# A change to a kernel

A Trainium2 kernel in raw Bass. Each change is traced through the code before it is run; then its result is given, and at the end why.

## The inputs

From the reference program:

~~~python
kernel_name = 'mk_gnn_resnorm_d2_gnn_r64_e0b596'
~~~

The reference program's inputs, by name, type and shape:

~~~text
x: float32 [100000, 32]
src: int32 [25000]
dst: int32 [25000]
edge_attr_16: float32 [25000, 16]
L0_gnn_drone_feat: float32 [64, 16]
L0_gnn_node_W: float32 [64, 32]
L0_gnn_node_b: float32 [64]
L0_gnn_drone_W: float32 [64, 16]
L0_gnn_drone_b: float32 [64]
L0_gnn_convW0: float32 [256, 64]
L0_gnn_att_src0: float32 [4, 64]
L0_gnn_att_dst0: float32 [4, 64]
L0_gnn_convb0: float32 [64]
L0_gnn_ln_g0: float32 [64]
L0_gnn_ln_b0: float32 [64]
L0_gnn_convW1: float32 [256, 64]
L0_gnn_att_src1: float32 [4, 64]
L0_gnn_att_dst1: float32 [4, 64]
L0_gnn_convb1: float32 [64]
L0_gnn_ln_g1: float32 [64]
L0_gnn_ln_b1: float32 [64]
L0_gnn_out_W: float32 [32, 64]
L0_gnn_out_b: float32 [32]
L1_gnn_W_bond: float32 [16, 1024]
L1_gnn_b_bond: float32 [1024]
L1_gnn_W_ih: float32 [96, 32]
L1_gnn_W_hh: float32 [96, 32]
L1_gnn_b_ih: float32 [96]
L1_gnn_b_hh: float32 [96]
~~~

## The kernel

This version passes the check below. Parts that the changes do not touch are left out, as marked.

~~~python
import numpy as np
import concourse.bass as bass
from concourse import mybir
from contextlib import ExitStack
F32 = mybir.dt.float32
I32 = mybir.dt.int32
ALU = mybir.AluOpType
ACT = mybir.ActivationFunctionType
AX = mybir.AxisListType
P = 128
N_NODES, N_EDGES = 100000, 25000
XF, HF, HEADS, BONDF, STEPS = 32, 64, 4, 16, 4
T = -(-N_EDGES // P)
# ... lines 14 to 17 left out
BT = 28
EB = T // BT
QB = BT // 4
PAY = 2 + BONDF
SORT_T, HEAD = 256, 64
MID, LIFT, IDX_BITS = N_NODES // 2, 256, 15
FAR = float(np.finfo(np.float32).max)
EPS = 1e-5
BIG = 1e30
PARTS = [(0, 512), (512, 384)]
# ... lines 28 to 33 stand in the diff
K_JUNK = K_EDGE + T
K_END = K_JUNK + T
W_H0A, W_H0B = 0, P
W_XW = [2 * P, 2 * P + 512]
W_IH = W_XW[1] + 512
W_HH = W_IH + 3 * P
W_COL = W_HH + 3 * P
(C_NODEB, C_DRONEB, C_OUTB, C_BIHR, C_BIHZ, C_BIHN, C_BHHR, C_BHHZ, C_BHHN) = range(9)
C_CONVB, C_G, C_B = [9, 12], [10, 13], [11, 14]
N_COL = 15
W_END = W_COL + N_COL
# ... lines 45 to 49 left out
V_DF = V_DW + P
V_END = V_DF + 1
D_WC = [0, P]
D_OA, D_OB = 2 * P, 3 * P
D_RS, D_RD = [4 * P, 4 * P + 24], [4 * P + 48, 4 * P + 72]
# ... lines 55 to 63 stand in the diff
        def sem(name):
            return ctx.enter_context(nc.semaphore(name))
        def dram(name, shape, dt):
            return nc.dram_tensor(name, shape, dt, kind="Internal").ap()
        lists = dram("lists", (2, HEAD + P * SORT_T), F32)
# ... lines 69 to 74 left out
        ht_dram = [dram(f"ht_dram{l}", (EB, P, QB * 512), F32) for l in range(2)]
        h1d_dram = dram("h1d_dram", (EB, P, QB * 256), F32)
        xs_dram = dram("xs_dram", (P, T * XF), F32)
        xt_dram = dram("xt_dram", (EB, P, QB * 256), F32)
# ... lines 79 to 81 left out
        wt = sb("wt", W_END)
        dv = sb("dv", D_END)
        r1 = sb("r1", T * HF)
        r2 = sb("r2", T * HF)
        r3 = sb("r3", 2 * QB * 512)
        stage = sb("stage", 2 * BT * HF)
        l12 = sb("l12", 12 * T)
# ... lines 89 to 91 left out
        ps = ctx.enter_context(nc.psum_tensor("ps", [P, 8, 512], F32))
        def k(c, n=P):
            return kc[:, c:c + n]
        ident = k(K_ID)
        def col(c):
            return wt[:, W_COL + c:W_COL + c + 1]
        def dcol(c):
            return dv[:, c:c + 1]
# ... lines 100 to 113 left out
        def barrier(eng, who, clear=()):
            ends[who] += 1
            eng.drain().then_inc(phase_ended, 1)
            if who == "sp":
# ... lines 118 to 120 left out
                eng.sem_inc(phase_begins, 1)
            else:
                eng.wait_ge(phase_begins, ends[who])
        def phase_sems(phase, names):
            return [nc.alloc_semaphore(name=f"{phase}_{n}") for n in names.split()]
        def phase_over(sems):
            for s in sems:
                nc.release_semaphore(s)
        def loop(eng, n, body):
            with eng.Fori(0, n // 2) as i:
                body(2 * i, i, 0)
                body(2 * i + 1, i, 1)
            body(n - 1, n // 2, 0)
# ... lines 134 to 142 left out
        x_in, h1_in, agg_in = sem("x_in"), sem("h1_in"), sem("agg_in")
# ... lines 144 to 149 left out
        prep_pe, prep_dve = sem("prep_pe"), sem("prep_dve")
        sentinel_ready = sem("sentinel_ready")
        fl, fl_pe = sem("fl"), sem("fl_pe")
        tl_d, tl_p = sem("tl_d"), sem("tl_p")
        sx, sx_act = sem("sx"), sem("sx_act")
# ... lines 155 to 160 stand in the diff
            sp.dma_start(wt[:], weights).then_inc(ld, 16)
            sp.dma_start(pw, prep).then_inc(ld, 16)
            sp.dma_start(src_t, src.rearrange("(p t) -> p t", t=T)).then_inc(ld_keys, 16)
            sp.dma_start(dst_t, dst.rearrange("(p t) -> p t", t=T)).then_inc(ld_keys, 16)
            sp.dma_start(pay_s[:, :, 2:PAY], attr.rearrange("(p t) c -> p t c", t=T)).then_inc(ld_pay, 16)
# ... lines 166 to 170 left out
        def prep_dve_(dve):
# ... lines 172 to 175 left out
            v.memset(dcol(D_EPS), EPS)
            dve.wait_ge(ld, 48)
            dve.wait_ge(prep_pe, 1)
            v.tensor_tensor(dcol(D_C0), ps[:, 0, 0:1], col(C_NODEB), ALU.add).then_inc(prep_dve, 1)
            dve.wait_ge(prep_dve, 1)
            v.tensor_tensor(dcol(D_C0), dcol(D_C0), col(C_DRONEB), ALU.add)
            for l in range(2):
                v.tensor_single_scalar(dv[:, D_WC[l]:D_WC[l] + P], ps[:, 1 + l, 0:P], 1.0 / HEADS, ALU.mult)
                v.tensor_copy(dv[:, D_RS[l]:D_RS[l] + 24], ps[:, 1 + l, 128:152])
# ... lines 185 to 197 stand in the diff
            mm(ps[:, 0, 0:1], pw[:, V_DW:V_DW + P], pw[:, V_DF:V_DF + 1], start=True, stop=True)
            for l in range(2):
                wh = [pw[:, V_WH[l] + h * P:V_WH[l] + (h + 1) * P] for h in range(HEADS)]
                for h in range(HEADS):
                    mm(ps[:, 1 + l, 0:P], wh[h], k(K_C64), start=h == 0, stop=h == HEADS - 1)
# ... lines 203 to 206 left out
                    mm(ps[:, 1 + l, 152:176], wh[h], pw[:, V_AD1[l] + 24 * h:V_AD1[l] + 24 * h + 24],
                       start=h == 0, stop=False)
                    mm(ps[:, 1 + l, 152:176], wh[h], pw[:, V_AD2[l] + 24 * h:V_AD2[l] + 24 * h + 24],
                       start=False, stop=h == HEADS - 1)
# ... lines 211 to 217 stand in the diff
        W = 2 * SORT_T
        pair = [r3[:, 2 * T + i * W:2 * T + (i + 1) * W] for i in range(2)]
        turn_sign = r3[:, 2 * T + 2 * W:2 * T + 2 * W + 7 * P].rearrange("p (k c) -> p k c", k=7)
        lay_f, lay_i = (r3[:, 3072 + i * 512:3584 + i * 512] for i in range(2))
        lay_i = lay_i.bitcast(I32)
        lay_g, lay_h = (r3[:, 4096 + i * 512:4608 + i * 512].bitcast(I32) for i in range(2))
        odd = r3[:, 5120:5121]
# ... lines 225 to 231 left out
        def sort_start(dve):
# ... lines 233 to 238 left out
            dve.sem_inc(pay_ready, 1)
# ... lines 240 to 244 left out
            chain_dv(dve, v.tensor_single_scalar(keyf, keyf, float(MID), ALU.subtract))
# ... lines 246 to 265 left out
        def sort_dve(dve):
# ... lines 267 to 277 left out
            def turn(sign):
                dve.sem_inc(s_turn, 1)
# ... lines 280 to 300 left out
            dve.sem_inc(lists_sorted, 1)
            dve.sem_inc(s_turn, 1)
# ... lines 303 to 335 left out
        dense_sems = phase_sems("dn", "in0 in1 sh0 sh1 sx0 sx1 tr xt hm h0 z2 s2 v2 l2 r2 f2 a2 h1 z3 s3 t1 t1e v3 l3 r3 f3 a3 "
# ... lines 337 to 340 left out
        phase_over(dense_sems)
        off = [0]
# ... lines 343 to 355 left out
        h2b, sq2, sq3, rs2, rs3 = wides[6:11]
# ... lines 357 to 362 left out
        def blk(ap, b):
            return ap[bass.ds(b, 1)].rearrange("o p f -> (o p) f")
# ... lines 365 to 368 left out
        class At:
# ... lines 370 to 375 left out
            def half(self, d):
# ... lines 377 to 394 left out
        def dense_sp(sp):
            def load(at_, d):
                sp.dma_start(xr[at_.ring(d, 2)], blk(x_blk, at_.block(d))).then_inc(n_in[at_.ring(d, 2)], 16)
            def body(at_):
                if at_.has(3):
                    after(sp, n_tr, at_, 1)
                    load(at_, 3)
                if at_.has(-2):
                    after(sp, n_t1e, at_, -2)
                    sp.dma_start(blk(h1_blk, at_.block(-2)), h1o[at_.ring(-2, 2)]).then_inc(n_sh[at_.ring(-2, 2)], 16)
                if at_.has(-4):
                    after(sp, n_t5e, at_, -4)
                    sp.dma_start(blk(x1_blk, at_.block(-4)), x1o[at_.ring(-4, 2)]).then_inc(n_sx[at_.ring(-4, 2)], 16)
            load(At(0, 0), 0)
            load(At(0, 0), 1)
# ... lines 410 to 413 left out
        def dense_pe(pe):
            mm, tr = nc.tensor.matmul, nc.tensor.transpose
            def body(at_):
                def split(first, weight, data, done):
                    for h in range(2):
                        m = mm(ps[:, first + h, :], weight[h] if isinstance(weight, tuple) else weight,
                               data[:, h * 512:(h + 1) * 512] if data.shape[1] > 512 else data, start=True, stop=True)
                    m.then_inc(done, 1)
                if at_.has(-1):
                    after(pe, n_h0, at_, -1)
                    after(pe, n_f2, at_, -2)
                    split(0, dv[:, D_WC[0]:D_WC[0] + P], hb[at_.ring(-1, 2)], n_z2)
                if at_.has(0):
                    after(pe, n_xt, at_, 0)
                    after(pe, n_t5e, at_, -4)
                    split(6, (wt[:, W_H0A:W_H0A + P], wt[:, W_H0B:W_H0B + P]), xt_b[at_.ring(0, 4)], n_hm)
# ... lines 430 to 436 stand in the diff
                    split(2, dv[:, D_WC[1]:D_WC[1] + P], h1b[at_.ring(-2, 2)], n_z3)
                if at_.has(-3):
                    after(pe, n_h2, at_, -3)
                    after(pe, n_h0, at_, 0)
                    mm(ps[:, 6, :], k(K_C32), xt_b[at_.ring(-3, 4)], start=True, stop=False)
                    mm(ps[:, 6, :], dv[:, D_OA:D_OA + P], h2b[:, 0:512], start=False, stop=False)
                    mm(ps[:, 6, :], dv[:, D_OB:D_OB + P], h2b[:, 512:1024], start=False, stop=True).then_inc(n_x1, 1)
                if at_.has(-2):
                    after(pe, n_l2, at_, -1)
                    for j in range(8):
                        t = tr(ps[:, 4 + j // 4, j % 4 * P:(j % 4 + 1) * P],
                               h1b[at_.ring(-2, 2)][:, j * P:(j + 1) * P], ident)
                    t.then_inc(n_t1, 1)
                if at_.has(-3):
                    after(pe, n_s4, at_, -3)
                    mm(ps[:, 7, :], dv[:, D_J32:D_J32 + P], sq4, start=True, stop=True).then_inc(n_v4, 1)
# ... lines 453 to 459 stand in the diff
                    after(pe, n_l4, at_, -3)
                    for j in range(4):
                        t = tr(ps[:, 7, j * P:(j + 1) * P], xr[at_.ring(1, 2)][:, j * P:(j + 1) * P], ident)
                    t.then_inc(n_tr, 1)
                if at_.has(-3):
                    after(pe, n_f4, at_, -3)
                    for j in range(4):
                        t = tr(ps[:, 6, j * P:(j + 1) * P], rs4[:, j * P:(j + 1) * P], ident)
                    t.then_inc(n_t5, 1)
            dense_rounds(pe, body)
        def dense_act(act):
            a = nc.scalar.activation
            def body(at_):
                def log(out_, in_, ready, at_d, done):
                    after(act, ready, at_, at_d)
                    a(out_, in_, ACT.Ln, bias=dcol(D_EPS)).then_inc(done, 1)
# ... lines 476 to 478 left out
                if at_.has(-1):
                    after(act, n_z2, at_, -1)
                    a(wide(sq2), two(0), ACT.Square, bias=dcol(D_BC[0])).then_inc(n_s2, 1)
                if at_.has(0):
                    after(act, n_hm, at_, 0)
                    after(act, n_h1, at_, -2)
                    a(wide(hb[at_.ring(0, 2)]), two(6), ACT.Identity, bias=dcol(D_C0)).then_inc(n_h0, 1)
                if at_.has(-1):
                    after(act, n_h1, at_, -2)
                    log(wide(rs2), two(4), n_v2, -1, n_l2)
                    power(rs2, n_l2, -1, n_r2)
                if at_.has(-2):
                    after(act, n_z3, at_, -2)
                    a(wide(sq3), two(2), ACT.Square, bias=dcol(D_BC[1])).then_inc(n_s3, 1)
                if at_.has(-3):
                    after(act, n_x1, at_, -3)
                    a(sq4, ps[:, 6, :], ACT.Square, bias=dcol(D_OBC)).then_inc(n_s4, 1)
# ... lines 496 to 501 left out
                if at_.has(1):
                    after(act, n_tr, at_, 1)
                    a(xt_b[at_.ring(1, 4)], ps[:, 7, :], ACT.Identity).then_inc(n_xt, 1)
# ... lines 505 to 508 left out
        def dense_dve(dve):
            v = nc.vector
            def scaled(at_, d, z, bias, rs, rooted, done):
                after(dve, rooted, at_, d)
                v.scalar_tensor_tensor(out=rs, in0=z, scalar=bias, in1=rs, op0=ALU.add, op1=ALU.mult).then_inc(done, 1)
            def shifted(at_, d, l, tn, scaled_, done):
                after(dve, scaled_, at_, d)
                v.tensor_scalar(tn, tn, col(C_G[l]), col(C_B[l]), ALU.mult, ALU.add).then_inc(done, 1)
# ... lines 517 to 519 left out
            def body(at_):
                if at_.has(-4):
                    after(dve, n_t5, at_, -4)
                    if at_.has(-6):
                        dve.wait_ge(n_sx[at_.ring(-4, 2)], 16 * at_.half(-4))
# ... lines 525 to 533 left out
                if at_.has(-2):
                    after(dve, n_t1, at_, -2)
                    if at_.has(-4):
                        dve.wait_ge(n_sh[at_.ring(-2, 2)], 16 * at_.half(-2))
# ... lines 538 to 623 left out
        def carry_pe(pe, kk, reverse=False):
# ... lines 625 to 627 left out
            tr(ps[0:kk, 6, 0:P], end_c[:, 0:kk], ident).then_inc(tl_p, 1)
            ntl["pe_d"] += 1
            pe.wait_ge(tl_d, ntl["pe_d"])
            tr(ps[:, 7, 0:kk], lanes[0:kk, (1 if reverse else 0):(1 if reverse else 0) + P],
               ident[0:kk, 0:kk]).then_inc(tl_p, 1)
            ntl["pe_d"] += 1
        y64 = r1[:].rearrange("p (f t) -> p f t", t=T)
        rows64 = r2[:].rearrange("p (t f) -> p t f", f=HF)
        xg = r1[:].rearrange("p (d t f) -> p d t f", d=2, f=XF)
        SB = BT * XF
        x1rows = r2[:, 0:T * XF].rearrange("p (t f) -> p t f", f=XF)
        stg = [stage[:, s * BT * HF:(s + 1) * BT * HF] for s in range(2)]
        ht = [r3[:, s * QB * 512:(s + 1) * QB * 512].rearrange("p (q h d c) -> p q h d c", q=QB, h=2, d=2)
              for s in range(2)]
        ht_flat = [r3[:, s * QB * 512:(s + 1) * QB * 512] for s in range(2)]
# ... lines 643 to 648 stand in the diff
            s_tr, s_xt, s_hm, s_ht, s_lg, s_l12, s_free, s_st, s_off = sems[4:]
            phase_over(sems)
            ahead_ht = 2 * l
            def sp_(sp):
                def load(b, slot):
                    if l == 0:
                        sp.dma_start(stg[slot].rearrange("p (d c) -> p d c", d=2),
                                     r1[:].rearrange("p (d c) -> p d c", d=2)[:, :, bass.ds(b * SB, SB)])\
                            .then_inc(s_in[slot], 16)
                    else:
                        sp.dma_start(stg[slot], r2[:, bass.ds(b * (BT * HF), BT * HF)])\
                            .then_inc(s_in[slot], 16)
                        sp.dma_start(ht[slot][:, :, :, 1, :],
                                     blk(h1d_dram, b).rearrange("p (q h c) -> p q h c", q=QB, h=2)
                                     ).then_inc(s_inh[slot], 16)
                def body(b, half, slot, ahead=True):
                    if ahead:
                        sp.wait_ge(s_l12, b + 1)
                        sp.sem_inc(s_off, 1)
                        sp.wait_ge((x_in, h1_in)[l], b + 2)
                        load(b + 1, 1 - slot)
                    sp.wait_ge(s_ht, QB * b + QB + ahead_ht)
                    sp.dma_start(blk(ht_dram[l], b), ht_flat[slot]).then_inc(s_st, 16)
                    if l == 0:
                        sp.dma_start(blk(xt_dram, b), xtb[slot]).then_inc(s_st, 16)
                    sp.wait_ge(s_st, (32 - 16 * l) * b + (32 - 16 * l))
                    sp.sem_inc(s_free, 1)
                sp.wait_ge((x_in, h1_in)[l], 1)
                sp.sem_inc(s_free, 2)
                load(0, 0)
                with sp.Fori(0, EB // 2) as i:
                    body(2 * i, i, 0)
                    body(2 * i + 1, i, 1)
                body(EB - 1, EB // 2, 0, ahead=False)
            def pe_(pe):
                mm, tr = nc.tensor.matmul, nc.tensor.transpose
                def body(b, half, slot):
                    pe.wait_ge(s_in[slot], 16 * half + 16)
                    if l == 1:
                        pe.wait_ge(s_inh[slot], 16 * half + 16)
                    def logits(q):
                        pe.wait_ge(s_ht, QB * b + q + 1 + ahead_ht)
# ... lines 691 to 695 left out
                        m.then_inc(s_lg, 1)
                    for q in range(QB):
                        pe.wait_ge((s_xt, s_ht)[l], QB * b + q + 1)
                        if l == 0:
                            tr(ps[:, q % 2, 0:P], stg[slot][:, q * P:(q + 1) * P], ident)
                            tr(ps[:, q % 2, P:2 * P], stg[slot][:, SB + q * P:SB + (q + 1) * P],
                               ident).then_inc(s_tr, 1)
                            pe.wait_ge(s_xt, QB * b + q + 3)
                            rhs = xtb[slot][:, q * 256:(q + 1) * 256]
                            mm(ps[:, 2 + q % 2, 0:256], wt[:, W_H0A:W_H0A + P], rhs, start=True, stop=True)
                            mm(ps[:, 2 + q % 2, 256:512], wt[:, W_H0B:W_H0B + P], rhs,
                               start=True, stop=True).then_inc(s_hm, 1)
                        else:
                            tr(ps[:, q % 2, 0:P], stg[slot][:, (2 * q) * P:(2 * q + 1) * P], ident)
                            tr(ps[:, q % 2, P:2 * P], stg[slot][:, (2 * q + 1) * P:(2 * q + 2) * P],
                               ident).then_inc(s_tr, 1)
# ... lines 712 to 715 left out
            def act_(act):
                a = nc.scalar.activation
                def body(b, half, slot):
                    act.wait_ge(s_free, b + 1)
                    for q in range(QB):
                        act.wait_ge(s_tr, QB * b + q + 1)
                        if l == 0:
                            a(xtb[slot][:, q * 256:(q + 1) * 256], ps[:, q % 2, 0:256],
                              ACT.Identity).then_inc(s_xt, 1)
                            act.wait_ge(s_hm, QB * b + q + 1)
                            a(ht[slot][:, q].rearrange("p h d c -> p (h d c)"), ps[:, 2 + q % 2, :],
                              ACT.Identity, bias=dcol(D_C0)).then_inc(s_ht, 1)
                        else:
                            a(ht[slot][:, q, :, 0, :], ps[:, q % 2, 0:256].rearrange("p (h c) -> p h c", h=2),
                              ACT.Identity).then_inc(s_ht, 1)
                    act.wait_ge(s_lg, QB * b + QB)
                    a(l12v[:, :, bass.ds(b * BT, BT)],
                      ps[:, 4 + slot, 0:12 * BT].rearrange("p (t j) -> p j t", j=12),
                      ACT.Identity).then_inc(s_l12, 1)
                act.sem_inc((s_xt, s_ht)[l], 2)
                act.sem_inc(s_l12, 1)
                loop(act, EB, body)
            return sp_, pe_, act_, sems
        nsx = [0]
        nar = [r2[:, i * HEADS * T:(i + 1) * HEADS * T].rearrange("p (h t) -> p h t", h=HEADS) for i in range(7)]
        def softmax_dve(dve, l):
# ... lines 742 to 782 left out
            dve.sem_inc(sx_act, 1)
# ... lines 784 to 821 left out
        def gat_values(l):
            sems = phase_sems(f"v{l}", "in0 in1 mm pr fd y")
            s_in = sems[0:2]
            s_mm, s_pr, s_fd, s_y = sems[2:]
            phase_over(sems)
            PB = 2 * QB
            def sp_(sp):
                def load(b, slot):
                    sp.dma_start(ht_flat[slot], blk(ht_dram[l], b)).then_inc(s_in[slot], 16)
                def body(b, half, slot):
                    sp.wait_ge(s_y, PB * b + 1)
                    load(b + 1, 1 - slot)
                load(0, 0)
                with sp.Fori(0, EB // 2) as i:
                    body(2 * i, i, 0)
                    body(2 * i + 1, i, 1)
            def pe_(pe):
                mm = nc.tensor.matmul
                def body(b, half, slot):
                    pe.wait_ge(s_in[slot], 16 * half + 16)
                    for j in range(PB):
                        pe.wait_ge(s_pr, PB * b + j + 1)
                        for d in range(2):
                            m = mm(ps[:, 2 * (j % 2) + d, :], ht[slot][:, j // 2, j % 2, d, :],
                                   wt[:, W_XW[l]:W_XW[l] + 512], start=True, stop=True)
                        m.then_inc(s_mm, 1)
                loop(pe, EB, body)
            def dve_(dve):
                v = nc.vector
                def finish(b, j):
                    g = j % 2
                    dve.wait_ge(s_pr, PB * b + j + 3)
                    v.tensor_tensor(fold[g], prod[g][:, 0:512], prod[g][:, 512:1024], ALU.add).then_inc(s_fd, 1)
                    dve.wait_ge(s_fd, PB * b + j + 1)
                    v.tensor_reduce(y64[:, :, bass.ds(b * BT + 2 * j, 2)].rearrange("p f t -> p t f"),
                                    fold[g].rearrange("p (t h f) -> p t f h", t=2, h=HEADS),
                                    AX.X, ALU.add).then_inc(s_y, 1)
                def body(b, half, slot):
                    for j in range(PB):
                        g = j % 2
                        dve.wait_ge(s_mm, PB * b + j + 1)
                        v.tensor_tensor(
                            prod[g].rearrange("p (d u f) -> p d u f", d=2, u=2 * HEADS),
                            ps[:, 2 * g:2 * g + 2, :].rearrange("p d (u f) -> p d u f", u=2 * HEADS),
                            alv[:, :, bass.ds(b * BT + 2 * j, 2), :].rearrange("p d t h -> p d (t h)")
                            .unsqueeze(3).broadcast_to([P, 2, 2 * HEADS, HF]),
                            ALU.mult).then_inc(s_pr, 1)
                        if j:
                            finish(b, j - 1)
                    finish(b, PB - 1)
                dve.sem_inc(s_pr, 2)
                loop(dve, EB, body)
            return sp_, pe_, dve_, sems
        nscn = [0]
        steps = nst[:, 0:16 * T]
        def tile_flags(dve, flag):
            nc.vector.tensor_copy(steps.rearrange("p (i t) -> p i t", t=T),
                                  flag.unsqueeze(1).broadcast_to([P, 16, T])).then_inc(sc, 1)
# ... lines 880 to 893 left out
        def gat_post(l):
            sems = phase_sems(f"p{l}", "in0 in1 sel tmp row tr st z zc sq v sd rs rt re r tn rl hn to oe free dma")
            s_in = sems[0:2]
            (s_sel, s_tmp, s_row, s_tr, s_st, s_z, s_zc, s_sq, s_v, s_sd, s_rs, s_rt, s_re, s_r, s_tn, s_rl,
             s_hn, s_to, s_oe, s_free, s_dma) = sems[2:]
            phase_over(sems)
# ... lines 900 to 906 left out
            def sp_(sp):
                def load(b, slot):
                    if l == 0:
                        sp.dma_start(res[slot].rearrange("p (q h c) -> p q h c", q=QB, h=2),
                                     blk(ht_dram[0], b).rearrange("p (q h d c) -> p q h d c", q=QB, h=2, d=2)
                                     [:, :, :, 1, :]).then_inc(s_in[slot], 16)
                    else:
                        sp.dma_start(res[slot], blk(h1d_dram, b)).then_inc(s_in[slot], 16)
                        sp.dma_start(xin[slot].rearrange("p (q c) -> p q c", q=QB),
                                     blk(xt_dram, b).rearrange("p (q d c) -> p q d c", q=QB, d=2)
                                     [:, :, 1, :]).then_inc(s_in[slot], 16)
                def body(b, half, slot, ahead=True):
                    if ahead:
                        sp.wait_ge(s_oe, NU * b + 2)
                        load(b + 1, 1 - slot)
                    if l == 0:
                        sp.wait_ge(s_hn, NU * b + NU)
                        sp.dma_start(blk(h1d_dram, b), hout[slot]).then_inc(s_dma, 16)
                        sp.wait_ge(s_dma, 16 * b + 16)
                        sp.sem_inc(s_free, 1)
# ... lines 927 to 935 left out
            def pe_(pe):
# ... lines 937 to 996 left out
            def act_(act):
                a = nc.scalar.activation
                def body(b, half, slot):
                    for i, couple in couples:
                        w = NU * b + i
                        def stats(kk):
                            for g, q0, nq in couple:
                                act.wait_ge(s_v, per * w + 2 * kk + g + 1)
                                a(prs[g][:, 0:4 * nq], ps[:, 4 + g, 0:4 * nq], ACT.Sqrt,
                                  bias=dcol(D_EPS)).then_inc(s_sd, 1)
# ... lines 1007 to 1013 left out
                        for g, q0, nq in couple:
                            act.wait_ge(s_z, per * w + g + 1)
                            a(psq[g][:, 0:nq * 256], ps[:, 2 + g, 0:nq * 256], ACT.Square,
                              bias=dcol(D_BC[l])).then_inc(s_sq, 1)
                            a(pzc[g][:, 0:nq * 256], ps[:, 2 + g, 0:nq * 256], ACT.Identity,
                              bias=dcol(D_BC[l])).then_inc(s_zc, 1)
# ... lines 1020 to 1024 left out
                        if l == 1:
                            for g, q0, nq in couple:
                                m = nq * P
                                act.wait_ge(s_z, 2 * w + 2 + g + 1)
                                a(psq[g][:, 0:m], ps[:, 6 + g, 0:m], ACT.Square,
                                  bias=dcol(D_OBC)).then_inc(s_sq, 1)
                                a(pzc[g][:, 0:m], ps[:, 6 + g, 0:m], ACT.Identity,
                                  bias=dcol(D_OBC)).then_inc(s_zc, 1)
                            stats(1)
                loop(act, EB, body)
            def dve_(dve):
# ... lines 1036 to 1083 left out
        off[0] = 0
# ... lines 1085 to 1112 left out
        def dgru_sp(sp):
            def load(t, s):
                sp.dma_start(gxr[s], blk(x1_blk, 3 * t + s)).then_inc(gi[s], 16)
# ... lines 1116 to 1335 left out
        def init_sp(sp):
            def load(b, slot):
                sp.dma_start(stg[slot].rearrange("p (d c) -> p d c", d=2),
                             r1[:].rearrange("p (d c) -> p d c", d=2)[:, :, bass.ds(b * SB, SB)])\
                    .then_inc(mi[slot], 16)
# ... lines 1341 to 1350 left out
            def body(b, half, slot):
                pe.wait_ge(mi[slot], 16 * half + 16)
                pe.wait_ge(mi_cp, 2 * b + 1)
                for d in range(2):
                    for q in range(QB):
                        t = tr(ps[:, 2 * d + q // 4, (q % 4) * P:(q % 4 + 1) * P],
                               stg[slot][:, d * SB + q * P:d * SB + (q + 1) * P], ident)
                t.then_inc(mi_tr, 1)
# ... lines 1359 to 1361 left out
            def body(b, half, slot):
                act.wait_ge(mi_tr, b + 1)
                for o, d in ((hs, 0), (hd, 1)):
                    for p, (c, n) in enumerate(PARTS):
                        last_ = a(o[:, bass.ds(b * SB + c, n)], ps[:, 2 * d + p, 0:n], ACT.Identity)
                last_.then_inc(mi_cp, 2)
# ... lines 1368 to 1370 left out
        mg_mm, mg_v, mg_pr, mg_rd, mg_y = (sem(f"mg_{n}") for n in ("mm", "v", "pr", "rd", "y"))
# ... lines 1372 to 1376 left out
        def msg_sp(sp):
            def load(b, slot):
                sp.dma_start(hq[slot], hd[:, bass.ds(b * SB, SB)]).then_inc(mg[slot], 16)
# ... lines 1380 to 1416 left out
            def body(b, half, slot):
                pe.wait_ge(mg[slot], 16 * half + 16)
                for q in range(QB):
                    msg_pe_group(pe, 0, b, hq[slot], q)
            loop(pe, EB, body)
        def msg_dve(dve):
            def body(b, half, slot):
                for q in range(QB):
                    msg_dve_group(dve, 0, b, q)
# ... lines 1426 to 1445 left out
            def body(b, half, slot):
                dve.wait_ge(r_free, EB * m + b + 1)
                form_rows(dve, b, slot, r_tmp, r_row, EB * m)
# ... lines 1449 to 1452 left out
        def rows_sp(sp, m):
            def body(b, half, slot):
                sp.wait_ge(r_row, EB * m + b + 1)
                sp.dma_start(agg_tab[0:EP, :].rearrange("(p t) f -> p (t f)", t=T)
                             [:, bass.ds(b * SB, SB)], ering[slot]).then_inc(r_st, 16)
                sp.wait_ge(r_st, 16 * EB * m + 16 * b + 16)
                sp.sem_inc(r_free, 1)
            loop(sp, EB, body)
            sp.sem_inc(agg_stored, 1)
# ... lines 1462 to 1485 left out
        def srcgru_act(act, m):
            s = es
            a = nc.scalar.activation
            def body(b, half, slot):
                for p, (c, n) in enumerate(PARTS):
                    w = 2 * EB * m + 2 * b + p
                    act.wait_ge(s["tr"], w + 1)
                    a(e_at[p], ps[:, 4 * p + 3, 0:n], ACT.Identity).then_inc(s["at"], 1)
                for p, (c, n) in enumerate(PARTS):
                    w = 2 * EB * m + 2 * b + p
                    act.wait_ge(s["mm"], 4 * w + 1)
                    a(e_r[p], ps[:, 4 * p, 0:n], ACT.Sigmoid, bias=dcol(D_BR)).then_inc(s["rz"], 1)
                    act.wait_ge(s["mm"], 4 * w + 2)
                    a(e_z[p], ps[:, 4 * p + 1, 0:n], ACT.Sigmoid, bias=dcol(D_BZ)).then_inc(s["rz"], 1)
                for p, (c, n) in enumerate(PARTS):
                    act.wait_ge(s["u"], 2 * EB * m + 2 * b + p + 1)
                    a(e_n[p], e_u[p], ACT.Tanh, bias=col(C_BIHN)).then_inc(s["n"], 1)
# ... lines 1503 to 1512 left out
        def new_state(dve, s, w, p, old, new, dc):
            v = nc.vector
            dve.wait_ge(s["n"], w + 1)
            v.tensor_tensor(e_d[p], old, e_n[p], ALU.subtract).then_inc(s["dc"], 1)
# ... lines 1517 to 1521 left out
        def srcgru_dve(dve, m):
            def body(b, half, slot):
                form_rows(dve, b, slot, es["tmp"], es["row"], EB * m)
                for p in range(2):
                    new_input(dve, es, 2 * EB * m + 2 * b + p, p, 4 * p + 2, 4 * p + 3,
                              6 * EB * m + 6 * b + p + 1)
                for p, (c, n) in enumerate(PARTS):
                    h = hs[:, bass.ds(b * SB + c, n)]
                    new_state(dve, es, 2 * EB * m + 2 * b + p, p, h, h, 6 * EB * m + 6 * b + 2 * p + 3)
            if m == 0:
                dve.sem_inc(es["h"], 2)
            loop(dve, EB, body)
        ed = {n: sem(f"d_{n}") for n in ("in0", "in1", "tr", "at", "mm", "rz", "u", "n", "dc", "h", "st", "free")}
        fring = [stage[:, (2 + s) * SB:(3 + s) * SB] for s in range(2)]
        def dst_sp(sp, m):
            s = ed
            def load(b, slot):
                sp.wait_ge(agg_in, EB * m + b + 1)
                sp.dma_start(fring[slot], ag[:, bass.ds(b * SB, SB)]).then_inc(s[f"in{slot}"], 16)
            def body(b, slot, ahead=True):
                sp.wait_ge(s["h"], 2 * EB * m + 2 * b + 4)
                sp.dma_start(hd[:, bass.ds(b * SB, SB)], hq[slot]).then_inc(s["st"], 16)
                sp.wait_ge(s["st"], 16 * EB * m + 16 * b + 16)
                sp.sem_inc(s["free"], 1)
                if ahead:
                    load(b + 2, slot)
# ... lines 1548 to 1556 left out
            def body(b, half, slot):
                before = gru(b, half, slot)
                for q in range(QB):
                    if before[q]:
                        before[q]()
                    msg(b - 1, 1 - slot, q)
# ... lines 1563 to 1570 left out
        def dst_pe(pe, m):
            s = ed
            mm, tr = nc.tensor.matmul, nc.tensor.transpose
            def gru(b, half, slot):
                def parts(p):
# ... lines 1576 to 1578 left out
                    def turn():
                        if p == 0:
                            pe.wait_ge(s[f"in{slot}"], 16 * (4 - slot) * m + 16 * half + 16)
# ... lines 1582 to 1601 left out
        def dst_act(act, m):
            s = ed
            a = nc.scalar.activation
            def body(b, half, slot):
                for p, (c, n) in enumerate(PARTS):
                    w = 2 * EB * m + 2 * b + p
                    act.wait_ge(s["tr"], w + 1)
                    a(e_at[p], ps[:, 0, 0:n], ACT.Identity).then_inc(s["at"], 1)
                    act.wait_ge(s["mm"], 4 * w + 1)
                    a(e_r[p], ps[:, 0, 0:n], ACT.Sigmoid, bias=dcol(D_BR)).then_inc(s["rz"], 1)
                    act.wait_ge(s["mm"], 4 * w + 2)
                    a(e_z[p], ps[:, 1, 0:n], ACT.Sigmoid, bias=dcol(D_BZ)).then_inc(s["rz"], 1)
                    act.wait_ge(s["u"], w + 2)
                    a(e_n[p], e_u[p], ACT.Tanh, bias=col(C_BIHN)).then_inc(s["n"], 1)
            loop(act, EB, body)
        def dst_dve(dve, m):
            s = ed
            def gru(b, half, slot):
                def parts(p):
# ... lines 1621 to 1624 left out
                    def second():
                        if p == 0:
                            dve.wait_ge(s["free"], EB * m + b + 1)
# ... lines 1628 to 1630 left out
            if m == 0:
                dve.sem_inc(s["u"], 1)
                dve.sem_inc(s["h"], 2)
                dve.sem_inc(s["free"], 2)
# ... lines 1635 to 1648 left out
        def final_pe(pe):
            mm, tr = nc.tensor.matmul, nc.tensor.transpose
            def body(b, half, slot):
                for p, (c, n) in enumerate(PARTS):
                    w = 2 * b + p
                    pe.wait_ge(fs["y"], w + 1)
                    mm(ps[:, 4 * p, 0:n], k(K_C32), e_u[p], start=True, stop=True).then_inc(fs["c"], 1)
# ... lines 1656 to 1662 left out
                for p, (c, n) in enumerate(PARTS):
                    pe.wait_ge(fs["rs"], 2 * b + p + 1)
                    tr(ps[0:n // XF, 4 * p + 1, P:2 * P], f_rs[p], ident).then_inc(fs["rt"], 1)
# ... lines 1666 to 1678 left out
            loop(pe, EB, body)
        def final_act(act):
            a = nc.scalar.activation
            def body(b, half, slot):
                for p, (c, n) in enumerate(PARTS):
                    act.wait_ge(fs["c"], 2 * b + p + 1)
                    a(e_z[p], ps[:, 4 * p, 0:n], ACT.Square).then_inc(fs["sq"], 1)
                    a(e_r[p], ps[:, 4 * p, 0:n], ACT.Identity).then_inc(fs["zc"], 1)
                for p, (c, n) in enumerate(PARTS):
                    act.wait_ge(fs["v"], 2 * b + p + 1)
                    a(f_rs[p], ps[:, 4 * p + 1, 0:n // XF], ACT.Sqrt, bias=dcol(D_EPS)).then_inc(fs["sd"], 1)
                for p, (c, n) in enumerate(PARTS):
                    act.wait_ge(fs["rt"], 2 * b + p + 1)
                    a(f_rt[p], ps[0:n // XF, 4 * p + 1, P:2 * P], ACT.Identity).then_inc(fs["re"], 1)
            loop(act, EB, body)
        def final_dve(dve):
            v = nc.vector
            def body(b, half, slot):
                for p, (c, n) in enumerate(PARTS):
                    v.tensor_tensor(e_u[p], x1s[:, bass.ds(b * SB + c, n)], hs[:, bass.ds(b * SB + c, n)],
                                    ALU.add).then_inc(fs["y"], 1)
                for p, (c, n) in enumerate(PARTS):
# ... lines 1701 to 1703 left out
                for p, (c, n) in enumerate(PARTS):
# ... lines 1705 to 1708 left out
                for p, (c, n) in enumerate(PARTS):
                    dve.wait_ge(fs["to"], 2 * b + p + 1)
                    v.tensor_copy(fin_rows[:, bass.ds(b * SB + c, n)], ps[:, 4 * p + 2, 0:n])\
                        .then_inc(fs["oe"], 1)
                dve.wait_ge(fs["oe"], 2 * b + 2)
# ... lines 1714 to 1720 stand in the diff
        @block.sync
        def _(sp):
            prep_sp(sp)
            barrier(sp, "sp")
            sp.wait_ge(pay_ready, 1)
# ... lines 1726 to 1728 left out
            sp.sem_inc(dense_done, 1)
            barrier(sp, "sp", dense_sems)
            for log, val, post in ((log0, val0, post0), (log1, val1, post1)):
                log[0](sp)
                barrier(sp, "sp", log[-1])
# ... lines 1734 to 1738 left out
            barrier(sp, "sp", gru_sems)
# ... lines 1740 to 1787 left out
        def _(act):
# ... lines 1789 to 1791 left out
            for l, (log, val, post) in enumerate(((log0, val0, post0), (log1, val1, post1))):
                log[2](act)
# ... lines 1794 to 1811 left out
        def _(dve):
            prep_dve_(dve)
            barrier(dve, "dve")
            sort_dve(dve)
            dense_dve(dve)
# ... lines 1817 to 1822 stand in the diff
                if l == 0:
                    flags_dve(dve, 1)
                tile_flags(dve, ns_f)
                barrier(dve, "dve")
                scan_y(dve, HF)
# ... lines 1828 to 1849 left out
        def _(pool):
            def scatter(table, index, rows, done):
                for t in range(T):
                    nc.gpsimd.indirect_dma_start(table, bass.IndirectOffsetOnAxis(ap=index(t), axis=0),
                                                 rows(t), None).then_inc(done, 16)
            def gather(rows, table, index, done):
                for t in range(T):
                    nc.gpsimd.indirect_dma_start(rows(t), None, table,
                                                 bass.IndirectOffsetOnAxis(ap=index(t), axis=0)).then_inc(done, 16)
            def scatter_blocks(table, index, rows, done, before):
                for t in range(T):
                    if t % BT == 0:
                        pool.wait_ge(rows_ready, before + t // BT + 1)
# ... lines 1863 to 1865 left out
            def gather_blocks(parts, arrived):
                for t in range(T + 1):
                    if t == T or (t > BT and t % BT == 4):
                        b = (t - 1) // BT if t == T else t // BT - 1
                        pool.wait_ge((got_even, got_odd)[b % 2], counts[b % 2])
                        pool.sem_inc(arrived, 1)
                    if t == T:
                        break
                    for rows, table, index in parts:
                        nc.gpsimd.indirect_dma_start(
                            rows(t), None, table, bass.IndirectOffsetOnAxis(ap=index(t), axis=0)
                        ).then_inc((got_even, got_odd)[t // BT % 2], 16)
# ... lines 1878 to 1984 left out
~~~

## The check

Each version is built for the chip and then run in the instruction-level simulator with its race detector on. The run must end, and the outputs must be finite and agree with the reference within bounds. A version can fail by a data race, a semaphore race, a deadlock, NaN or inf, wrong values, a read of memory that it has not written, or a refusal by the build. The simulator fills memory that was never written with NaN and refuses most reads of bytes that still belong to an earlier tile.

## Change 1, to the kernel above

~~~diff
--- before.py
+++ after.py
@@ -28,6 +28,7 @@
 UNITS = [(0, 2), (2, 2), (4, 2), (6, 1)]
 ALL = 16 * T
 K_ID, K_C64, K_C32 = (i * P for i in range(3))
+K_J64 = 3 * P
 K_J2, K_J4 = 4 * P, 4 * P + 2
 K_IOTA = 4 * P + 6
 K_EDGE = K_IOTA + 512
@@ -55,9 +56,10 @@
 D_C0 = 4 * P + 96
 D_BC = [D_C0 + 1, D_C0 + 2]
 D_OBC, D_EPS, D_BR, D_BZ, D_NBZ = D_C0 + 3, D_C0 + 4, D_C0 + 5, D_C0 + 6, D_C0 + 7
-D_J64 = D_C0 + 8
-D_J32 = D_J64 + P
-D_END = D_J32 + P
+D_J32 = D_C0 + 8
+D_XL = [D_J32 + P, D_J32 + P + 48]
+D_LC = D_J32 + P + 96
+D_END = D_LC + 24
 def build(nc, x, src, dst, attr, consts, weights, prep, bondw, sel, out):
     ctx = ExitStack()
     with ctx:
@@ -155,6 +157,7 @@
         sc = sem("sc")
         pw = r1[:, 0:V_END]
         fill = alpha[:, 0:128]
+        h0t = r3[:, 2 * T:2 * T + 2 * P]
         pos_fill = alpha[:, 128:128 + NP // P].bitcast(I32)
         def prep_sp(sp):
             sp.dma_start(kc[:], consts).then_inc(ld, 16)
@@ -185,13 +188,16 @@
                 v.tensor_copy(dv[:, D_RD[l]:D_RD[l] + 24], ps[:, 1 + l, 152:176])
                 v.tensor_copy(dcol(D_BC[l]), ps[:, 1 + l, 176:177])
             v.tensor_copy(dv[:, D_OA:D_OA + 2 * P], ps[:, 3, 0:2 * P])
-            v.tensor_tensor(dv[:, D_J64:D_J64 + P], ident, k(K_C64), ALU.subtract)
+            v.tensor_copy(h0t, ps[:, 4, 0:2 * P])
+            v.tensor_tensor(k(K_J64), ident, k(K_C64), ALU.subtract)
             v.tensor_tensor(dv[:, D_J32:D_J32 + P], ident, k(K_C32), ALU.subtract)
             v.tensor_copy(dcol(D_OBC), ps[:, 3, 256:257])
             v.tensor_tensor(dcol(D_BR), col(C_BIHR), col(C_BHHR), ALU.add)
             v.tensor_tensor(dcol(D_BZ), col(C_BIHZ), col(C_BHHZ), ALU.add).then_inc(prep_dve, 1)
             dve.wait_ge(prep_dve, 2)
-            v.tensor_single_scalar(dcol(D_NBZ), dcol(D_BZ), -1.0, ALU.mult)
+            v.tensor_single_scalar(dcol(D_NBZ), dcol(D_BZ), -1.0, ALU.mult).then_inc(prep_dve, 1)
+            dve.wait_ge(prep_pe, 2)
+            v.tensor_copy(dv[:, D_XL[0]:D_XL[0] + 120], ps[:, 5, 0:120])
         def prep_pe_(pe):
             mm = nc.tensor.matmul
             pe.wait_ge(ld, 48)
@@ -211,7 +217,19 @@
                 mm(ps[:, 1 + l, 176:177], k(K_C64), col(C_CONVB[l]), start=True, stop=True)
             mm(ps[:, 3, 0:P], pw[:, V_OA:V_OA + P], k(K_C32), start=True, stop=True)
             mm(ps[:, 3, P:2 * P], pw[:, V_OB:V_OB + P], k(K_C32), start=True, stop=True)
-            mm(ps[:, 3, 256:257], k(K_C32), col(C_OUTB), start=True, stop=True).then_inc(prep_pe, 1)
+            mm(ps[:, 3, 256:257], k(K_C32), col(C_OUTB), start=True, stop=True)
+            for h in range(2):
+                w = nc.tensor.transpose(ps[:, 4, h * P:(h + 1) * P],
+                                        wt[:, (W_H0A, W_H0B)[h]:(W_H0A, W_H0B)[h] + P], ident)
+            w.then_inc(prep_pe, 1)
+            pe.wait_ge(prep_dve, 3)
+            for d, r in ((0, D_RS[0]), (1, D_RD[0])):
+                for h in range(2):
+                    mm(ps[:, 5, 48 * d + 24 * h:48 * d + 24 * h + 24], h0t[:, h * P:(h + 1) * P], dv[:, r:r + 24],
+                       start=True, stop=True)
+            c0 = dcol(D_C0).broadcast_to([P, P])
+            mm(ps[:, 5, 96:120], c0, dv[:, D_RS[0]:D_RS[0] + 24], start=True, stop=False)
+            mm(ps[:, 5, 96:120], c0, dv[:, D_RD[0]:D_RD[0] + 24], start=False, stop=True).then_inc(prep_pe, 1)
         src_t, dst_t = r3[:, 0:T].bitcast(I32), r3[:, T:2 * T].bitcast(I32)
         pay_s = nst[:].rearrange("p (t c) -> p t c", c=PAY)
         pay_si = nst[:].bitcast(I32).rearrange("p (t c) -> p t c", c=PAY)
@@ -430,7 +448,7 @@
                 if at_.has(-1):
                     after(pe, n_s2, at_, -1)
                     after(pe, n_l3, at_, -3)
-                    split(4, dv[:, D_J64:D_J64 + P], sq2, n_v2)
+                    split(4, k(K_J64), sq2, n_v2)
                 if at_.has(-2):
                     after(pe, n_h1, at_, -2)
                     after(pe, n_f3, at_, -3)
@@ -453,7 +471,7 @@
                 if at_.has(-2):
                     after(pe, n_s3, at_, -2)
                     after(pe, n_t1e, at_, -2)
-                    split(4, dv[:, D_J64:D_J64 + P], sq3, n_v3)
+                    split(4, k(K_J64), sq3, n_v3)
                 if at_.has(1):
                     pe.wait_ge(n_in[at_.ring(1, 2)], 16 * at_.half(1) + 16)
                     after(pe, n_h0, at_, 0)
@@ -643,6 +661,89 @@
         xtb = [r2[:, s * QB * 256:(s + 1) * QB * 256] for s in range(2)]
         l12v = l12[:].rearrange("p (j t) -> p j t", j=12)
         alv = alpha[:].rearrange("p (d t h) -> p d t h", d=2, h=HEADS)
+        def gat_logits0():
+            sems = phase_sems("g0", "in0 in1 tr xt hm ht lg l12 free st off")
+            s_in = sems[0:2]
+            s_tr, s_xt, s_hm, s_ht, s_lg, s_l12, s_free, s_st, s_off = sems[2:]
+            phase_over(sems)
+            COUPLES = [(0, 2), (2, 2), (4, 2), (6, 1)]
+            NC = len(COUPLES)
+            def sp_(sp):
+                def load(b, slot):
+                    sp.dma_start(stg[slot].rearrange("p (d c) -> p d c", d=2),
+                                 r1[:].rearrange("p (d c) -> p d c", d=2)[:, :, bass.ds(b * SB, SB)])\
+                        .then_inc(s_in[slot], 16)
+                def body(b, half, slot, ahead=True):
+                    if ahead:
+                        sp.wait_ge(s_tr, NC * b + 1)
+                        sp.sem_inc(s_off, 1)
+                        sp.wait_ge(x_in, b + 2)
+                        load(b + 1, 1 - slot)
+                    sp.wait_ge(s_ht, NC * b + NC + 2)
+                    sp.wait_ge(s_xt, NC * b + NC + 2)
+                    sp.dma_start(blk(ht_dram[0], b), ht_flat[slot]).then_inc(s_st, 16)
+                    sp.dma_start(blk(xt_dram, b), xtb[slot]).then_inc(s_st, 16)
+                    sp.wait_ge(s_st, 32 * b + 32)
+                    sp.sem_inc(s_free, 1)
+                sp.wait_ge(x_in, 1)
+                sp.sem_inc(s_free, 2)
+                load(0, 0)
+                with sp.Fori(0, EB // 2) as i:
+                    body(2 * i, i, 0)
+                    body(2 * i + 1, i, 1)
+                body(EB - 1, EB // 2, 0, ahead=False)
+            def pe_(pe):
+                mm, tr = nc.tensor.matmul, nc.tensor.transpose
+                def body(b, half, slot):
+                    pe.wait_ge(s_in[slot], 16 * half + 16)
+                    for c, (q0, nq) in enumerate(COUPLES):
+                        w, g = NC * b + c, c % 2
+                        pe.wait_ge(s_xt, w + 1)
+                        for q in range(nq):
+                            for d in range(2):
+                                t = tr(ps[:, g, (2 * q + d) * P:(2 * q + d + 1) * P],
+                                       stg[slot][:, d * SB + (q0 + q) * P:d * SB + (q0 + q + 1) * P], ident)
+                        t.then_inc(s_tr, 1)
+                        pe.wait_ge(s_xt, w + 3)
+                        pe.wait_ge(s_ht, w + 1)
+                        rhs = xtb[slot][:, q0 * 256:(q0 + nq) * 256]
+                        for h in range(2):
+                            m = mm(ps[:, 2 + 2 * g + h, 0:nq * 256], wt[:, (W_H0A, W_H0B)[h]:(W_H0A, W_H0B)[h] + P],
+                                   rhs, start=True, stop=True)
+                        m.then_inc(s_hm, 1)
+                        if c == 0:
+                            pe.wait_ge(s_l12, b + 1)
+                        for q in range(q0, q0 + nq):
+                            for d in range(2):
+                                m = mm(ps[:, 6 + slot, 48 * q:48 * q + 48],
+                                       xtb[slot][:, q * 256 + d * P:q * 256 + (d + 1) * P],
+                                       dv[:, D_XL[d]:D_XL[d] + 48], start=d == 0, stop=d == 1)
+                    m.then_inc(s_lg, 1)
+                loop(pe, EB, body)
+            def act_(act):
+                a = nc.scalar.activation
+                def body(b, half, slot):
+                    act.wait_ge(s_free, b + 1)
+                    for c, (q0, nq) in enumerate(COUPLES):
+                        w, g = NC * b + c, c % 2
+                        act.wait_ge(s_tr, w + 1)
+                        a(xtb[slot][:, q0 * 256:(q0 + nq) * 256], ps[:, g, 0:nq * 256], ACT.Identity).then_inc(s_xt, 1)
+                        act.wait_ge(s_hm, w + 1)
+                        a(ht[slot][:, q0:q0 + nq].rearrange("p q h d c -> p h q (d c)"),
+                          ps[:, 2 + 2 * g:4 + 2 * g, 0:nq * 256].rearrange("p h (q e) -> p h q e", q=nq),
+                          ACT.Identity, bias=dcol(D_C0)).then_inc(s_ht, 1)
+                act.sem_inc(s_xt, 2)
+                act.sem_inc(s_ht, 2)
+                loop(act, EB, body)
+            def dve_(dve):
+                def body(b, half, slot):
+                    dve.wait_ge(s_lg, b + 1)
+                    nc.vector.tensor_tensor(
+                        l12v[:, :, bass.ds(b * BT, BT)], ps[:, 6 + slot, 0:12 * BT].rearrange("p (t j) -> p j t", j=12),
+                        dv[:, D_LC:D_LC + 12].unsqueeze(2).broadcast_to([P, 12, BT]), ALU.add).then_inc(s_l12, 1)
+                dve.sem_inc(s_l12, 2)
+                loop(dve, EB, body)
+            return sp_, pe_, act_, dve_, sems
         def gat_logits(l):
             sems = phase_sems(f"g{l}", "in0 in1 inh0 inh1 tr xt hm ht lg l12 free st off")
             s_in, s_inh = sems[0:2], sems[2:4]
@@ -1714,7 +1815,7 @@
                 dve.sem_inc(rows_ready, 1)
             dve.wait_ge(fs["ld"], 32)
             loop(dve, EB, body)
-        log0, log1 = gat_logits(0), gat_logits(1)
+        log0, log1 = gat_logits0(), gat_logits(1)
         val0, val1 = gat_values(0), gat_values(1)
         post0, post1 = gat_post(0), gat_post(1)
         block = ctx.enter_context(nc.Block())
@@ -1817,6 +1918,8 @@
             barrier(dve, "dve")
             flags_dve(dve, 0)
             for l, (log, val, post) in enumerate(((log0, val0, post0), (log1, val1, post1))):
+                if l == 0:
+                    log[3](dve)
                 barrier(dve, "dve")
                 softmax_dve(dve, l)
                 val[2](dve)
~~~

### Trace

**Step 1, the hunks in order.**
- Constants: new `K_J64 = 3 * P` in `kc`.
- `dv` layout: `D_J64` leaves; `D_J32`, `D_XL`, `D_LC`, `D_END` are recomputed.
- `h0t` is r3 columns 2T to 2T+2P.
- `prep_dve_`: a copy of bank 4 to `h0t`, J64 written to `kc`, a third `prep_dve` increment, a wait for `prep_pe` 2, a copy of bank 5 to `dv`.
- `prep_pe_`: two transposes into bank 4, a wait for `prep_dve` 3, six matmuls into bank 5, second `prep_pe` increment.
- Dense: two `split(4, ...)` calls take `k(K_J64)`.
- New `gat_logits0`: 11 semaphores, banks 0 to 7, `stg`, `xtb`, `ht`, `l12`.
- `log0` is built from it, and the vector stream calls `log[3](dve)` for l == 0.

**Step 2, column ranges.** `K_ID, K_C64, K_C32` fill 0 to 383 and `K_J2` starts at 512, so 384 to 511 carries no printed name. `D_RD[1]` ends at 4P+96 = `D_C0`. J32 takes D_C0+8 to +136, XL +136 to +232, LC +232 to +256. The old end was D_C0+264, so `dv` shrinks by 8 columns. Any other use of `D_J64` would lie in omitted lines; none is printed.

**Step 3, does h0t collide in prep?** T = 196, so `h0t` is r3 392 to 647. The key loads use 0 to 391, and `turn_sign` begins at 392 + 1024 = 1416. `pair` shares the bytes, but is a sort buffer, and `sort_dve` follows `barrier(dve, "dve")`. PE's reads of `h0t` end before `prep_pe` reaches 2, for which the vector queue waits before that barrier. Omitted prep lines cannot be checked.

**Step 4, the prep handshake.** PE reads `wt` and `ident` after `ld` 48, which covers consts, weights and prep. The bank 4 transposes precede `prep_pe` 1; DVE copies them after that wait. DVE increments: C0 first add 1, BZ 2, NBZ 3. PE waits for 3. Are the earlier D_RS, D_C0 and `h0t` writes complete at 3? The Trainium skill's PSUM page gives the VectorE queue as strict FIFO with engine-attached updates firing on completion, and all these writes precede NBZ. PE cannot wait for itself: 3 needs only `prep_pe` 1. The copy of 120 columns waits for `prep_pe` 2. No cycle.

**Step 5, bank 5 and the algebra.** The outputs are 0:24, 24:48, 48:72, 72:96, each start and stop True, then 96:120 as start True followed by start False. A start clears the bank's bits, but every earlier group is closed, and nothing comes between the last two, so the sum accumulates. `h0t` half h is W_h transposed, so lhsT.T @ rhs = W_h @ RS, which is right for x.T W RS. `c0` is `[P,1]` broadcast to `[P,P]`, giving c0·RS + c0·RD in every row. A zero-step stationary operand remains within dim 0 for partitions. The copy lands XL[0] at 0, XL[1] at 48, LC at 96. Using `D_LC:+12` for all tiles needs c0 and RS to repeat over the two 64-row halves; the `unsqueeze(2)` add and the two-tile layout of H0A are consistent with it, the constants being outside the print.

**Step 6, K_J64.** It is written after `ld` 48, so the consts load cannot overwrite it, and it is read in dense, after the barrier. Same value as the old J64.

**Step 7, new phase, PE and ACT.** w = 4b + c, g = c % 2.
- First trip, w = 0: `s_xt` 2 ≥ 1, transposes to bank 0, `s_tr` 1. ACT (`s_free` 2 ≥ 1) copies, `s_xt` 3. PE needs 3, and `s_ht` 2 ≥ 1; matmuls to banks 2, 3; `s_hm` 1; ACT makes `s_ht` 3.
- Middle, w = 9: `s_xt` ≥ 10 means copies 0 to 7 done, so bank 1's last reader (w = 7) has finished. `s_ht` ≥ 10 frees banks 4, 5 likewise.
- Last, w = 27, nq = 1: 256 columns; the ht slice is q = 6.
The ht output is (h, q, 256) with steps 256, 512, 1, and the input is (h bank, q, e): same order, four dims.

**Step 8, is xtb overwritten while the logit matmuls read it?** This is a new reader. ACT in block b waits `s_free` b+1, covering the store of b−2, and `s_tr` 4b+1. That transpose follows every block b−2 logit matmul on PE, and the skill's TensorE page says matmuls complete in program order. It holds.

**Step 9, logit banks.** Columns 48q to 48q+47 reach 336 = 12·28. Each q does d = 0 start and d = 1 accumulate, adjacent. `s_lg` is incremented once per block. DVE starts `s_l12` at 2; PE waits b+1: for b = 2 it needs 3, the add of block 0, which last read bank 6. For b = 6, 7 needs adds 0 to 4. The DVE add has one PSUM input, an SBUF broadcast and an SBUF output: legal. The PE write and the DVE read use opposite banks.

**Step 10, SP.** `load(b + 1)` waits `s_tr` 4b+1, so block b−1's transposes of that stage slot are over. Stores wait `s_ht` and `s_xt` at 4b+6, i.e. 2 plus all 4b+4 copies. `s_st` 32b+32 follows both stores before `s_free`. Slot 0 loads 0, 2, 4, 6 give 64 = 16·3+16. The two removed-path waits on `s_l12` before loading are replaced by `s_tr`, sufficient since DVE never reads `stg`.

**Step 11, the vector stream.** DVE was idle toward this phase; now `log[3]` follows `flags_dve(dve, 0)`. PE stops at `s_l12` ≥ 1 until flags is through. Could flags need PE work placed after `log[1](pe)`? `fl_pe` suggests a PE share, but its place is in omitted lines. Banks 6 and 7 are used by `carry_pe`; PE's first write to bank 6 waits for DVE's increment, queued after flags, though a sequencer `sem_inc` alone does not prove completion of flags' last PSUM read. Whether such a read stays unwaited is not printed.

**Step 12, phase ends.** `log[-1]` is still `sems`; `log0[0..2]` keep their roles; for l == 1 `log[3]` is never called. `l12` is written before the barrier's drain and read in softmax afterwards.

**Step 13, weighing.** No printed line yields a fault. The riskiest new access is ACT's rewrite of `xtb` against the logit matmuls, closed by `act.wait_ge(s_tr, w + 1)`. What remains is the unseen flags interplay on banks 6, 7 and PE order, and the constants' structure. The forecast is a pass.

Verdict before the run: it passes the check (chance of passing: 80 in 100).

### Result

The version passed the check. It also gave the right result on a Trainium2 chip.

## Why change 1 passed

A near version failed with a data race:

~~~text
RaceCondition: Single-core race (core 0)
READ(r2) without proper synchronization with prior op WRITE(r2) which is Activation instruction #544, but this READ is only synchronized with Activation instructions through #543. The current op is SDMA packets on HWDGE queue of SP (qSPDynamicHW) engines 0,1,2,3,4,5,6,7,8,9,10,11,12,13,14,15 (#160 on engine 0).
Prior Instruction I-7898 : ACT Activation wait:S[g0_tr]>=R[Activation_tmp_7895] out=[dt.float32@r2_set+1024:[[12544, 128], [1, 512]]] in=[dt.float32@ps_set:[[4096, 128], [1, 512]], 0, 1, 0] func=ActivationFunctionType.Identity  update:S[g0_xt]++1
[cut]
~~~

From that version to this one:

~~~diff
--- before.py
+++ after.py
@@ -680,5 +680,6 @@
                         sp.wait_ge(x_in, b + 2)
                         load(b + 1, 1 - slot)
-                    sp.wait_ge(s_ht, NC * b + NC)
+                    sp.wait_ge(s_ht, NC * b + NC + 2)
+                    sp.wait_ge(s_xt, NC * b + NC + 2)
                     sp.dma_start(blk(ht_dram[0], b), ht_flat[slot]).then_inc(s_st, 16)
                     sp.dma_start(blk(xt_dram, b), xtb[slot]).then_inc(s_st, 16)
~~~

The place where it could most easily have broken is SP's store of `xtb[slot]` and `ht_flat[slot]`. ACT starts both counters with credits, `act.sem_inc(s_xt, 2)` and `act.sem_inc(s_ht, 2)`, so a wait for all four couples of block b must ask for 4b+4 plus 2. `sp.wait_ge(s_ht, NC * b + NC + 2)` does so.

The near version waited only for `NC * b + NC`. That value is reached once couples 0 and 1 of the block are stored in `ht`. ACT issues an xt copy, then an ht copy, per couple, so the next instruction is the xt copy of couple 2. The message names it: Activation #544 writes `r2` from 1024, 512 wide, which is q0 = 4 times 256 in slot 0, and SP was ordered only through #543.

In this version the last ht copy also stands behind the last xt copy. It waits for `s_hm`, whose matmul waits for `s_xt` at w+3. The added `s_xt` wait is therefore likely redundant; a version with only the `s_ht` correction was not run.

The deciding rule comes from the code: a wait on a pre-credited semaphore must include the credit. The message confirms the gap.

The trace in hindsight. The forecast was right. Step 10 decided it: it recounted the store waits as 4b+6, "2 plus all 4b+4 copies", which is exactly what the near version lacked.

One false detail. Step 10: "The two removed-path waits on s_l12": the old path had one, `sp.wait_ge(s_l12, b + 1)`.

Steps 2, 3, 5 and 11 rested partly on left-out lines. The pass settles, for this run, the doubts on the flags phase with banks 6 and 7 and on the repeated constants behind `D_LC:D_LC + 12`.

To carry over. When a new producer and consumer phase gives a semaphore starting credits, check every wait on it, including another engine's store wait, for the credit added to the count of real completions.
